# A change to a kernel

A Trainium2 kernel in raw Bass. Each change is traced through the code before it is run; then its result is given, and at the end why.

## The inputs

From the reference program:

~~~python
kernel_name = 'mk_conv_seq_d1_conv_nchw512_1da565'
_drawn_inputs = setup_inputs
def setup_inputs(seed: int = 0):
    np.random.seed(seed)
    _w = jnp.asarray
    def _rec_inputs():
        import jax
        import jax.numpy as jnp
        _gk = jax.random.key(seed)
        x = 7.22e-05 + 1 * jax.random.normal(jax.random.fold_in(_gk, 1), (16, 512, 32, 32), jnp.float32)
        return x
    x = _rec_inputs()
    def _L0_conv_setup():
        import jax, jax.numpy as jnp
        import numpy as np
        NUM_HEADS = 8
        NUM_GROUPS = 32
        EPS = 1e-05
        def group_norm(x, w, b):
            B, C, H, W = x.shape
            xg = x.reshape(B, NUM_GROUPS, -1)
            mean = xg.mean(axis=-1, keepdims=True)
            var = xg.var(axis=-1, keepdims=True)
            xg = (xg - mean) * jax.lax.rsqrt(var + EPS)
            return xg.reshape(B, C, H, W) * w[None, :, None, None] + b[None, :, None, None]
        key = jax.random.key(seed)
        ks = jax.random.split(key, 3)
        B, C, H, W = (16, 512, 32, 32)
        x = jax.random.normal(ks[0], (B, C, H, W), dtype=jnp.float32)
        norm_w = jnp.ones((C,), jnp.float32)
        norm_b = jnp.zeros((C,), jnp.float32)
        qkv_w = jax.random.normal(ks[1], (3 * C, C), dtype=jnp.float32) * C ** (-0.5)
        qkv_b = jnp.zeros((3 * C,), jnp.float32)
        proj_w = jax.random.normal(ks[2], (C, C), dtype=jnp.float32) * C ** (-0.5)
        proj_b = jnp.zeros((C,), jnp.float32)
        return {'x': x, 'norm_w': norm_w, 'norm_b': norm_b, 'qkv_w': qkv_w, 'qkv_b': qkv_b, 'proj_w': proj_w, 'proj_b': proj_b}
    _L0_conv_all = _L0_conv_setup()
    _L0_conv_in = {k: v for k, v in _L0_conv_all.items() if k in ('norm_w', 'norm_b', 'qkv_w', 'qkv_b', 'proj_w', 'proj_b', )}
    del _L0_conv_all
    return {
        "x": x,
        "L0_conv_norm_w": _L0_conv_in["norm_w"],
        "L0_conv_norm_b": _L0_conv_in["norm_b"],
        "L0_conv_qkv_w": _L0_conv_in["qkv_w"],
        "L0_conv_qkv_b": _L0_conv_in["qkv_b"],
        "L0_conv_proj_w": _L0_conv_in["proj_w"],
        "L0_conv_proj_b": _L0_conv_in["proj_b"],
    }
def setup_inputs(seed=0):
    import zlib
    import numpy as np
    out = dict(_drawn_inputs(seed))
    spreads = {'L0_conv_norm_w': (1.0, 0.2),
     'L0_conv_norm_b': (0.0, 0.1),
     'L0_conv_qkv_b': (0.0, 0.1),
     'L0_conv_proj_b': (0.0, 0.1)}
    factors = {}
    for name, (base, spread) in spreads.items():
        noise = np.random.default_rng([zlib.crc32(name.encode()), seed]).standard_normal(out[name].shape)
        drawn = base * np.exp(spread * noise) if base else spread * noise
        out[name] = jnp.asarray(drawn.astype(out[name].dtype))
    for name, factor in factors.items():
        out[name] = (out[name] * factor).astype(out[name].dtype)
    return out
~~~

## The kernel

This version passes the check below. Parts that the changes do not touch are left out, as marked.

~~~python
from contextlib import ExitStack
import numpy as np
import concourse.bass as bass
from concourse import mybir
ALU = mybir.AluOpType
ACT = mybir.ActivationFunctionType
AX_X = mybir.AxisListType.X
F32 = mybir.dt.float32
F16 = mybir.dt.float16
P = 128
GROUPS = 32
EPS = 1e-5
TINY = 1e-30
P_SHIFT = 6.0 * float(np.log(2.0))
M_SCALE = 64.0
INV_SCALE = 4096.0
def ds(start, size):
    return bass.ds(start, size)
def build_attention_block(nc, x, norm_w, norm_b, qkv_w, qkv_b, proj_w, proj_b, ident_in, group_in, out):
    B, C, H, W = x.shape
    L = H * W
    HEADS = 8
    D = C // HEADS
    CT = C // P
    LT = L // P
    PAIRS = HEADS // 2
    T = B * PAIRS
    HALF = L // 2
    UNITS = LT
    ROWS = 3 * C + C
    RT = ROWS // P
    SCALE = float(D) ** -0.5
    assert D == 64 and HALF == 512 and CT == 4 and LT == 8 and PAIRS == CT
    Q0, Q1, K0, K1, V0, V1, O0, O1 = range(8)
    def side_uses(t):
        return 6 + 6 * t if isinstance(t, int) and t < PAIRS else 8 * t - 2
    EARLY_TILE = {3: 1, 4: 3, 5: 5, 6: 6}
    LATE_TILE = {2: 0, 3: 2, 4: 4, 6: 7}
    x_tiles = x.rearrange("b (t p) h w -> (b t) p (h w)", p=P)
    out_tiles = out.rearrange("b (t p) h w -> (b t) p (h w)", p=P)
    value_rows = nc.dram_tensor("value_rows", [2, C], F32, kind="Internal").ap()
    with ExitStack() as ctx:
        def sb(name, shape, dt=F32):
            return ctx.enter_context(nc.sbuf_tensor(name, shape, dt))
        def sem(name):
            return ctx.enter_context(nc.semaphore(name))
        def sems(name):
            return [sem(f"{name}{i}") for i in range(2)]
        w_hi = sb("w_hi", [P, CT, ROWS], F16)
        w_lo = sb("w_lo", [P, CT, ROWS], F16)
        h_hi = sb("h_hi", [P, 2 * CT, L], F16)
        h_lo = sb("h_lo", [P, 2 * CT, L], F16)
        o_hi = sb("o_hi", [P, 2 * PAIRS, L], F16)
        o_lo = sb("o_lo", [P, 2 * PAIRS, L], F16)
        x_norm = sb("x_norm", [P, L])
        x_res = [sb(f"x_res{i}", [P, HALF]) for i in range(2)]
# ... lines 57 to 76 left out
        ident16 = sb("ident16", [P, P], F16)
        group_mean = sb("group_mean", [P, P])
        ones = sb("ones", [P, 2])
        neg_max = [sb(f"neg_max{i}", [P, LT]) for i in range(2)]
# ... lines 81 to 95 left out
        stats = sb("stats", [P, 2, 6])
        mean_var = sb("mean_var", [P, 2])
        g_mean = sb("g_mean", [P, 1])
        dev = sb("dev", [P, 1])
        dev2 = sb("dev2", [P, 1])
        spread = sb("spread", [P, 1])
        var_eps = sb("var_eps", [P, 1])
# ... lines 103 to 106 left out
        def w_row(t):
            return row_homes[t // 8][:, (t % 8) * C : (t % 8 + 1) * C]
        rows = o_pair[:].rearrange("p a l -> p (a l)").rearrange("p (r c) -> p r c", r=4)
        NORM_W, NORM_B, V_BIAS, V_SCALE = range(4)
        score = [ctx.enter_context(nc.psum_tensor(f"score{i}", [P, 2, HALF], F32)) for i in range(2)]
        maxes = ctx.enter_context(nc.psum_tensor("maxes", [P, L], F32))
        pv = ctx.enter_context(nc.psum_tensor("pv", [P, HALF], F32))
        side = ctx.enter_context(nc.psum_tensor("side", [P, HALF], F32))
# ... lines 115 to 128 left out
        s_gmean = sem("s_gmean")
        s_dve = sem("s_dve")
        s_spread = sem("s_spread")
        s_gvar = sem("s_gvar")
        s_vareps = sem("s_vareps")
# ... lines 134 to 138 left out
        s_side_free = sem("s_side_free")
# ... lines 140 to 173 left out
        s_denom = sem("s_denom")
# ... lines 175 to 182 left out
        def steps(eng, pair, flush):
            pair(0, before=False, after=True, qkv=True, norm=True, proj=False)
            for t in range(1, PAIRS):
                pair(t, before=True, after=True, qkv=True, norm=True, proj=False)
            with eng.Fori(PAIRS, T - PAIRS - 1) as t:
                pair(t, before=True, after=True, qkv=True, norm=True, proj=True)
            with eng.Fori(T - PAIRS - 1, T - 1) as t:
                pair(t, before=True, after=True, qkv=True, norm=False, proj=True)
            pair(T - 1, before=True, after=False, qkv=False, norm=False, proj=True)
            flush()
        def proj_uses(t, after_qkv):
            return side_uses(t) + (6 if after_qkv else 0)
        LAST_USES = side_uses(T - 1) + 2
        @block.sync
        def _(sp):
            def wait_passed(semaphore, value):
                sp.wait_ge(semaphore, value)
                sp.sem_inc(s_passed["sp"], 1)
# ... lines 201 to 205 left out
            sp.dma_start(ident[:], ident_in).then_inc(s_setup_in, 16)
            sp.dma_start(group_mean[:], group_in).then_inc(s_setup_in, 16)
            qkv_rows = qkv_w.rearrange("(t p) c -> p t c", p=P)
            sp.dma_start(row_homes[0].rearrange("p (t c) -> p t c", c=C), qkv_rows[:, 0:8, :]).then_inc(s_w_in, 16)
# ... lines 210 to 219 left out
            def load_x(m):
                sp.dma_start(x_norm[:], x_tiles[ds(m, 1), :, :].rearrange("a p l -> p (a l)")).then_inc(s_xn, 16)
# ... lines 222 to 225 left out
            def load_scores(par):
                r = slice(D * par, D * par + D)
                sp.dma_start(q_a[par][0:D, :], qk[r, 0, 0, :]).then_inc(s_load_a[par], 16)
                sp.dma_start(k_a[par][0:D, :], qk[r, 0, 1, :]).then_inc(s_load_a[par], 16)
                sp.dma_start(q_a[par][D:P, :], qk[r, 1, 0, :]).then_inc(s_load_a[par], 16)
                sp.dma_start(k_a[par][D:P, :], qk[r, 0, 1, :]).then_inc(s_load_a[par], 16)
                sp.dma_start(q_b[par][0:D, :], qk[r, 0, 0, :]).then_inc(s_load_b[par], 16)
                sp.dma_start(k_b[par][0:D, :], qk[r, 1, 1, :]).then_inc(s_load_b[par], 16)
            def load_values(par):
                sp.dma_start(v_head[par][:], v_new[:, par, :, :]).then_inc(s_load_v[par], 16)
            def shift(g, par):
                r = slice(D * par, D * par + D)
                for qh in range(2):
                    wait_passed(s_oraw, 2 * g + qh + 1)
                    cols = slice(qh * HALF, (qh + 1) * HALF)
                    sp.dma_start(o_sum[r, cols], o_raw[qh][0:D, :]).then_inc(s_oshift[qh], 16)
                    sp.dma_start(o_part[r, cols], o_raw[qh][D:P, :]).then_inc(s_oshift[qh], 16)
            def load_residual(t):
                wait_passed(s_yx, 2 + 2 * (t - PAIRS))
                for qh in range(2):
                    sp.dma_start(x_res[qh][:], x_tiles[ds(t - PAIRS, 1), :, qh * HALF : (qh + 1) * HALF].rearrange("a p l -> p (a l)")).then_inc(s_res[qh], 16)
            def store(t):
                for qh in range(2):
                    wait_passed(s_yx, 2 + 2 * (t - PAIRS) + qh + 1)
                    sp.dma_start(out_tiles[ds(t - PAIRS, 1), :, qh * HALF : (qh + 1) * HALF].rearrange("a p l -> p (a l)"), y_tile[qh][:]).then_inc(s_out[qh], 16)
# ... lines 251 to 253 left out
            load_values(0)
            def pair(t, before, after, qkv, norm, proj):
                g = 2 * t
                if before:
                    wait_passed(s_exp, UNITS * g)
                load_scores(1)
                if before:
                    wait_passed(s_pfree, 4 + UNITS * g)
                load_values(1)
                if norm:
                    wait_passed(s_hlo, t + CT + 1)
                    load_x(t + CT + 1)
# ... lines 266 to 269 left out
                if after:
                    wait_passed(s_qklo, 2 + 4 * (t + 2))
                    wait_passed(s_exp, UNITS * (g + 1))
                    load_scores(0)
                wait_passed(s_olo, t + 1)
                wait_passed(s_ohi, t + 1)
                shift(g, 0)
                if after:
                    wait_passed(s_vlo, 2 * (t + 2))
                    wait_passed(s_pfree, 4 + UNITS * (g + 1))
                    load_values(0)
                if proj:
                    store(t)
            def flush():
                shift(HEADS * B - 1, 1)
                with sp.Fori(T, T + PAIRS) as t:
                    load_residual(t)
                    store(t)
            steps(sp, pair, flush)
            for i in range(2):
                sp.wait_ge(s_out[i], 16 + 16 * T)
        @block.tensor
        def _(pe):
            pe.wait_ge(s_setup_in, 16 * 6)
            for t in range(RT):
                pe.wait_ge(s_wrow, t + 1)
                if t >= 2:
                    pe.wait_ge(s_wlo, t - 1)
                for c in range(CT):
                    mm = pe.transpose(score[t % 2][:, 0, c * P : (c + 1) * P], w_row(t)[:, c * P : (c + 1) * P], ident[:])
                mm.then_inc(s_wt, 1)
            pe.wait_ge(s_wlo, RT)
            pe.wait_ge(s_consts, 1)
            def group_product(m):
                pe.wait_ge(s_stats, m + 1)
                pe.matmul(maxes[:, 0:1], group_mean[:], mean_var[:, 0:1], start=True, stop=True).then_inc(s_gmean, 1)
            def group_spread(m):
                pe.wait_ge(s_spread, m + 1)
                pe.matmul(maxes[:, 1:2], group_mean[:], spread[:], start=True, stop=True).then_inc(s_gvar, 1)
            for m in range(CT + 1):
                group_product(m)
                group_spread(m)
            def half_of_products(w0, rhs_hi, rhs_lo, slot, qh, part):
                cols = slice(qh * HALF, (qh + 1) * HALF)
                for c in range(2 * part, 2 * part + 2):
                    r_hi, r_lo = (r[:, ds(slot + c, 1), cols].rearrange("p a l -> p (a l)") for r in (rhs_hi, rhs_lo))
                    pe.matmul(side[:], w_hi[:, c, ds(w0, P)], r_hi, start=(c == 0), stop=False)
                    pe.matmul(side[:], w_hi[:, c, ds(w0, P)], r_lo, start=False, stop=False)
                    mm = pe.matmul(side[:], w_lo[:, c, ds(w0, P)], r_hi, start=False, stop=(c == CT - 1))
                return mm
            def value_products(pair_of, slot, vh, part):
                for lt in range(4 * vh + 2 * part, 4 * vh + 2 * part + 2):
                    dst = side[:, (lt % 4) * P : (lt % 4 + 1) * P]
                    for c in range(CT):
                        hh, hl = (h[:, ds(slot + c, 1), lt * P : (lt + 1) * P].rearrange("p a l -> p (a l)") for h in (h_hi, h_lo))
                        wh, wl = (w[:, c, ds(2 * C + P * pair_of, P)] for w in (w_hi, w_lo))
                        pe.matmul(dst, hh, wh, start=(c == 0), stop=False)
                        pe.matmul(dst, hh, wl, start=False, stop=False)
                        mm = pe.matmul(dst, hl, wh, start=False, stop=(c == CT - 1))
                return mm
            def side_product(uses, target, group, part):
                if part == 0:
                    pe.wait_ge(s_side_free, uses + group + 1)
                slot = CT * ((target // CT) % 2) if isinstance(target, int) else CT * ((target >> 2) & 1)
                of = target % CT if isinstance(target, int) else target & 3
                if group in (V0, V1):
                    mm = value_products(of, slot, group - V0, part)
                elif group in (O0, O1):
                    mm = half_of_products(3 * C + P * of, o_hi, o_lo, slot, group - O0, part)
                else:
                    mm = half_of_products((C if group >= K0 else 0) + P * of, h_hi, h_lo, slot, group % 2, part)
                if part == 1:
                    mm.then_inc(s_side_full, 1)
            def max_tile(g, par, t):
                if t == 0:
                    pe.wait_ge(s_load_a[par], 64 * (g // 2 + 1) if isinstance(g, int) else 64 * (g >> 1) + 64)
                else:
                    pe.wait_ge(s_maxed, LT * g + t)
                for half in range(2):
                    mm = pe.matmul(maxes[:, half * HALF : (half + 1) * HALF], q_a[par][:, t * P : (t + 1) * P],
                                   k_a[par][:, half * HALF : (half + 1) * HALF], start=True, stop=True)
                mm.then_inc(s_max, 1)
            def max_rows(g, par):
                pe.wait_ge(s_mcols, g + 1)
                for t in range(LT):
                    mm = pe.matmul(maxes[0:2, t * P : (t + 1) * P], neg_max_parts[par][:, t, :], ident16[:], start=True, stop=True)
                mm.then_inc(s_mrow, 1)
            def scores(t, par, j):
                g = 2 * t + par
                qh, kp = divmod(j, 4)
                if j == 0:
                    pe.wait_ge(s_load_b[par], 32 * (t + 1))
                    pe.wait_ge(s_mrows, g + 1)
                pe.wait_ge(s_free[j % 2], UNITS // 2 * g + j // 2 + 1)
                cols = slice(qh * HALF, (qh + 1) * HALF)
                for i in range(2):
                    keys = slice((2 * kp + i) * P, (2 * kp + i + 1) * P)
                    pe.matmul(score[j % 2][:, i, :], k_a[par][:, keys], q_a[par][:, cols], start=True, stop=False)
                    mm = pe.matmul(score[j % 2][:, i, :], k_b[par][0 : D + 2, keys], q_b[par][0 : D + 2, cols], start=False, stop=True)
                mm.then_inc(s_full[j % 2], 1)
            def values(g, par, j):
                kp = j % 4
                if j == 0:
                    pe.wait_ge(s_load_v[par], 16 * (g // 2 + 1) if isinstance(g, int) else 16 * (g >> 1) + 16)
                if kp == 0 and not (isinstance(g, int) and g == 0 and j == 0):
                    pe.wait_ge(s_oraw, 2 * g + j // 4)
                pe.wait_ge(s_plo, 4 + UNITS * g + j + 1)
                for i in range(2):
                    v = v_head[par][:, 2 * kp + i, :]
                    pe.matmul(pv[:], v, p_hi[j % 4][:, i, :], start=(kp == 0 and i == 0), stop=False)
                    mm = pe.matmul(pv[:], v, p_lo[j % 4][:, i, :], start=False, stop=(kp == 3 and i == 1))
                mm.then_inc(s_pfree, 1)
            def softmax_sums(g, par):
                pe.wait_ge(s_acc, 2 * (g + 1))
                for t in range(LT):
                    mm = pe.matmul(maxes[:, 8 + t : 9 + t], key_sums[2 * par + t // 4][:, (t % 4) * P : (t % 4 + 1) * P], ones[:, 0:1],
                                   start=True, stop=True)
                mm.then_inc(s_z, 1)
            def inverse_rows(g):
                pe.wait_ge(s_invparts, g + 1)
                for t in range(LT):
                    for part in range(2):
                        mm = pe.matmul(maxes[:, t * P : (t + 1) * P], inv_parts[:, part, t : t + 1].to_broadcast([P, P]), ident16[:],
                                       start=(part == 0), stop=(part == 1))
                mm.then_inc(s_invrow, 1)
            pe.wait_ge(s_hlo, CT)
            for group in range(6):
                for part in range(2):
                    side_product(0, 0, group, part)
            pe.wait_ge(s_hlo, CT + 1)
            for t in range(LT):
                max_tile(0, 0, t)
            max_rows(0, 0)
            def pair(t, before, after, qkv, norm, proj):
                for par in range(2):
                    g = 2 * t + par
                    previous = before or par == 1
                    following = after or par == 0
                    for j in range(UNITS):
                        scores(t, par, j)
                        if j == 0 and par == 1 and norm:
                            group_product(t + CT + 1)
                        if j == 1 and par == 1 and norm:
                            group_spread(t + CT + 1)
                        if j >= 2:
                            values(g, par, j - 2)
                        elif previous:
                            values(g - 1, 1 - par, UNITS - 2 + j)
                        if j == 2 and previous:
                            inverse_rows(g - 1)
                        if following and j in EARLY_TILE:
                            max_tile(g + 1, 1 - par, EARLY_TILE[j])
                        if j == UNITS - 1 and following:
                            max_rows(g + 1, 1 - par)
                        group = (UNITS * par + j) // 2
                        if group in (Q0, V0) and j == 0 and qkv:
                            pe.wait_ge(s_hlo, CT * ((t + 1) >> 2) + CT)
                            pe.sem_inc(s_passed["pe"], 1)
                        if group < O0 and qkv:
                            side_product(side_uses(t), t + 1, group, j % 2)
                        if group >= O0 and proj:
                            if group == O0 and j % 2 == 0:
                                pe.wait_ge(s_olo, 1 + t)
                                pe.wait_ge(s_ohi, 1 + t)
                            side_projection(t, group, j % 2, qkv)
                        if following and j in LATE_TILE:
                            if LATE_TILE[j] == 0 and previous:
                                pe.wait_ge(s_denom, g)
                            max_tile(g + 1, 1 - par, LATE_TILE[j])
                        if j == 1 and par == 1 and norm:
                            pe.wait_ge(s_vareps, t + CT + 2)
                        if j == 1 and previous:
                            softmax_sums(g - 1, 1 - par)
            def side_projection(t, group, part, after_qkv):
                uses = proj_uses(t, after_qkv) - O0
                side_product(uses, t - PAIRS, group, part)
            def flush():
                g = HEADS * B - 1
                for j in range(2):
                    values(g, 1, UNITS - 2 + j)
                softmax_sums(g, 1)
                inverse_rows(g)
                pe.wait_ge(s_olo, 1 + T)
                pe.wait_ge(s_ohi, 1 + T)
                with pe.Fori(0, CT) as c:
                    for group in (O0, O1):
                        for part in range(2):
                            side_product(LAST_USES + 2 * c - O0, T - PAIRS + c, group, part)
            steps(pe, pair, flush)
        @block.scalar
        def _(act):
            for i in range(2):
                act.sem_inc(s_free[i], 1)
            act.sem_inc(s_side_free, 1)
            for t in range(RT):
                act.wait_ge(s_wt, t + 1)
                act.activation(w_hi[:, :, t * P : (t + 1) * P], score[t % 2][:, 0, :].rearrange("p (c r) -> p c r", c=CT),
                               ACT.Copy).then_inc(s_whi, 1)
            def slot_of(m):
                return ds(m % (2 * CT) if isinstance(m, int) else m & (2 * CT - 1), 1)
            def normed_high(m):
                act.wait_ge(s_xnorm, m + 1)
                act.sem_inc(s_passed["act"], 1)
                act.activation(h_hi[:, slot_of(m), :].rearrange("p a l -> p (a l)"), x_norm[:], ACT.Copy).then_inc(s_hhi, 1)
            for m in range(CT + 1):
                normed_high(m)
            def side_out(uses, target, group):
                act.wait_ge(s_side_full, uses + group + 1)
                if group in (V0, V1):
                    vh = group - V0
                    if not (isinstance(target, int) and target == 0):
                        act.wait_ge(s_load_v[1], 16 * target)
                    act.activation(v_new[:, :, 4 * vh : 4 * vh + 4, 0:D], side[:].rearrange("p (t n d) -> p n t d", t=4, n=2),
                                   ACT.Copy).then_inc(s_vhi, 1)
                    return
                of = target % CT if isinstance(target, int) else target & 3
                column = ds((PAIRS if group >= K0 else 0) + of, 1)
                act.wait_ge(s_qklo, 4 * target + group + 1)
                act.sem_inc(s_passed["act"], 1)
                act.activation(qk_full[group % 2][:], side[:], ACT.Identity, bias=qk_bias[:, column],
                               scale=qk_scale[:, column]).then_inc(s_qkfull, 1)
                act.wait_ge(s_qkfull, 4 * target + group + 1)
                act.sem_inc(s_side_free, 1)
            def projected(uses, t, qh):
                act.wait_ge(s_side_full, uses + qh + 1)
                act.wait_ge(s_out[qh], 16 + 16 * (t - PAIRS))
                act.sem_inc(s_passed["act"], 1)
                r = 3 * CT + (t % CT if isinstance(t, int) else t & 3)
                act.activation(y_tile[qh][:], side[:], ACT.Identity, bias=bias[:, ds(r, 1)], scale=row_scale[:, ds(r, 1)]).then_inc(s_y, 1)
                act.wait_ge(s_y, 2 * (t - PAIRS) + qh + 1)
                act.sem_inc(s_side_free, 1)
            def exponentials(t, par, j):
                g = 2 * t + par
                u = UNITS * g + j
                act.wait_ge(s_full[j % 2], UNITS // 2 * g + j // 2 + 1)
                act.wait_ge(s_plo, u + 1)
                act.wait_ge(s_keysum, u + 1)
                act.activation(prob[j % 4], score[j % 2][:], ACT.Exp, bias=exp_bias[:, 0:1], scale=SCALE).then_inc(s_exp, 1)
                act.wait_ge(s_exp, u + 1)
                act.sem_inc(s_free[j % 2], 1)
                act.wait_ge(s_pfree, u + 1)
                act.activation(p_hi[j % 4], prob[j % 4], ACT.Copy).then_inc(s_phi, 1)
            def max_rows(g, par):
                act.wait_ge(s_mrow, g + 1)
                act.activation(q_b[par][D : D + 2, :], maxes[0:2, :], ACT.Copy).then_inc(s_mrows, 1)
            def output(g, qh):
                act.wait_ge(s_pfree, 4 + 4 * (2 * g + qh + 1))
                act.wait_ge(s_oshift[qh], 32 * g + 32)
                act.activation(o_raw[qh][:], pv[:], ACT.Copy).then_inc(s_oraw, 1)
            def denominators(g, par):
                act.wait_ge(s_invrow, g + 1)
                if par == 0:
                    act.wait_ge(s_omul, g // 2 + 1 if isinstance(g, int) else (g >> 1) + 1)
                r = slice(D * par, D * par + D)
                act.activation(denom[r, :], maxes[r, :], ACT.Copy, scale=1.0 / INV_SCALE).then_inc(s_denom, 1)
            def output_high(q):
                act.wait_ge(s_omul, 1 + q + 1)
                act.sem_inc(s_passed["act"], 1)
                act.activation(o_hi[:, slot_of(q), :].rearrange("p a l -> p (a l)"), o_sum, ACT.Copy).then_inc(s_ohi, 1)
            for group in range(6):
                side_out(0, 0, group)
            max_rows(0, 0)
            def pair(t, before, after, qkv, norm, proj):
                for par in range(2):
                    g = 2 * t + par
                    previous = before or par == 1
                    following = after or par == 0
                    for j in range(UNITS):
                        exponentials(t, par, j)
                        if j == 1 and previous:
                            output(g - 1, 1)
                        if j == 2 and previous:
                            denominators(g - 1, 1 - par)
                        if j == 5:
                            output(g, 0)
                        if par == 0 and j == 5 and before:
                            output_high(t - 1)
                        if par == 1 and j == 3 and norm:
                            normed_high(t + CT + 1)
                        if j == UNITS - 1 and following:
                            max_rows(g + 1, 1 - par)
                        group = (UNITS * par + j) // 2
                        if j % 2 == 1:
                            if group < O0 and qkv:
                                side_out(side_uses(t), t + 1, group)
                            if group >= O0 and proj:
                                projected(proj_uses(t, qkv), t, group - O0)
            def flush():
                g = HEADS * B - 1
                output(g, 1)
                denominators(g, 1)
                output_high(T - 1)
                with act.Fori(0, CT) as c:
                    for qh in range(2):
                        projected(LAST_USES + 2 * c, T + c, qh)
            steps(act, pair, flush)
        @block.vector
        def _(dve):
            chain = [0]
            def link(ins):
                chain[0] += 1
                ins.then_inc(s_setup_v, 1)
                dve.wait_ge(s_setup_v, chain[0])
            dve.sem_inc(s_plo, 4)
            dve.sem_inc(s_qklo, 2)
            dve.sem_inc(s_yx, 2)
# ... lines 576 to 583 left out
            def fold(t, bias_row, scale_row):
                link(dve.tensor_tensor_reduce(denom[:, 0:C], w_row(t), rows[:, bias_row, :], 1.0, 0.0,
                                              ALU.mult, ALU.add, bias_w[:, t : t + 1]))
                link(dve.tensor_tensor(w_row(t), w_row(t), rows[:, scale_row, :], ALU.mult))
                link(dve.tensor_reduce(row_max[:, t : t + 1], w_row(t), AX_X, ALU.max, apply_absolute_value=True))
            def scale_rows(t0, t1, with_bias):
                r = slice(t0, t1)
                link(dve.tensor_tensor(bias[:, r], bias_w[:, r], bias_in[:, r], ALU.add))
                if with_bias:
                    link(dve.tensor_scalar(bias_abs[:, r], bias[:, r], -1.0, None, ALU.mult))
                    link(dve.tensor_tensor(bias_abs[:, r], bias_abs[:, r], bias[:, r], ALU.max))
                    link(dve.tensor_tensor(row_max[:, r], row_max[:, r], bias_abs[:, r], ALU.max))
                link(dve.tensor_scalar(row_scale[:, r], row_max[:, r], TINY, None, ALU.max))
                link(dve.reciprocal(row_inv[:, r], row_scale[:, r]))
            def low_rows(t):
                dve.wait_ge(s_whi, t + 1)
                dve.tensor_tensor(w_lo[:, :, t * P : (t + 1) * P], score[t % 2][:, 0, :].rearrange("p (c r) -> p c r", c=CT),
                                  w_hi[:, :, t * P : (t + 1) * P], ALU.subtract).then_inc(s_wlo, 1)
            def split_rows(t0, t1):
                for t in range(t0, t1):
                    dve.tensor_scalar(w_row(t), w_row(t), row_inv[:, t : t + 1], None, ALU.mult).then_inc(s_wrow, 1)
                    if t > t0:
                        low_rows(t - 1)
                low_rows(t1 - 1)
            for t in range(3 * CT):
                fold(t, NORM_B, NORM_W)
            scale_rows(0, 2 * CT, True)
            scale_rows(2 * CT, 3 * CT, False)
            dve.sem_inc(s_vscale, 1)
            link(dve.tensor_tensor(qk_scale[:, 0:PAIRS], row_scale[:, 0:PAIRS], row_scale[:, PAIRS : 2 * PAIRS], ALU.mult))
            link(dve.memset(qk_scale[:, PAIRS:], 1.0))
            link(dve.tensor_tensor(qk_bias[:, 0:PAIRS], bias[:, 0:PAIRS], row_scale[:, PAIRS : 2 * PAIRS], ALU.mult))
            link(dve.tensor_tensor(qk_bias[:, PAIRS:], bias[:, PAIRS : 2 * PAIRS], row_inv[:, PAIRS : 2 * PAIRS], ALU.mult))
            split_rows(0, 3 * CT)
            dve.wait_ge(s_vscale_in, 32)
            for t in range(3 * CT, RT):
                fold(t, V_BIAS, V_SCALE)
            scale_rows(3 * CT, RT, False)
            split_rows(3 * CT, RT)
            def statistics(m):
                dve.wait_ge(s_xn, 16 * (m + 1))
                for half in range(2):
                    dve.bn_stats(stats[:, half, :], x_norm[:, half * HALF : (half + 1) * HALF]).then_inc(s_bn, 1)
                dve.wait_ge(s_bn, 2 * (m + 1))
                dve.sem_inc(s_passed["dve"], 1)
                dve.bn_aggr(mean_var[:], stats[:].rearrange("p a s -> p (a s)")).then_inc(s_stats, 1)
            def spreads(m):
                dve.wait_ge(s_gmean, m + 1)
                dve.tensor_copy(g_mean[:], maxes[:, 0:1]).then_inc(s_dve, 1)
                dve.wait_ge(s_dve, 3 * m + 1)
                dve.tensor_tensor(dev[:], mean_var[:, 0:1], g_mean[:], ALU.subtract).then_inc(s_dve, 1)
                dve.wait_ge(s_dve, 3 * m + 2)
                dve.tensor_tensor(dev2[:], dev[:], dev[:], ALU.mult).then_inc(s_dve, 1)
                dve.wait_ge(s_dve, 3 * m + 3)
                dve.tensor_tensor(spread[:], dev2[:], mean_var[:, 1:2], ALU.add).then_inc(s_spread, 1)
            def variance(m):
                dve.wait_ge(s_gvar, m + 1)
                dve.tensor_scalar(var_eps[:], maxes[:, 1:2], EPS, None, ALU.add).then_inc(s_vareps, 1)
            def normalise(m):
                dve.wait_ge(s_rstd, m + 1)
                dve.tensor_scalar(x_norm[:], x_norm[:], g_mean[:], rstd[:], ALU.subtract, ALU.mult).then_inc(s_xnorm, 1)
            for m in range(CT + 1):
                statistics(m)
                spreads(m)
                variance(m)
                normalise(m)
            def side_low(target, group):
                if group in (V0, V1):
                    vh = group - V0
                    new = v_new[:, :, 4 * vh : 4 * vh + 4, :]
                    dve.wait_ge(s_vhi, 2 * target + vh + 1)
                    dve.tensor_tensor(new[:, :, :, D : 2 * D], side[:].rearrange("p (t n d) -> p n t d", t=4, n=2),
                                      new[:, :, :, 0:D], ALU.subtract).then_inc(s_vlo, 1)
                    dve.wait_ge(s_vlo, 2 * target + vh + 1)
                    dve.sem_inc(s_side_free, 1)
                    return
                cols = slice((group % 2) * HALF, (group % 2 + 1) * HALF)
                hi, lo = (qk[:, part, group // K0, cols] for part in range(2))
                if group == Q0 and not (isinstance(target, int) and target == 0):
                    dve.wait_ge(s_load_a[1], 64 * target)
                    dve.wait_ge(s_load_b[1], 32 * target)
                dve.wait_ge(s_qkfull, 4 * target + group + 1)
                dve.tensor_copy(hi, qk_full[group % 2][:]).then_inc(s_qkhi, 1)
                dve.wait_ge(s_qkhi, 4 * target + group + 1)
                dve.tensor_tensor(lo, qk_full[group % 2][:], hi, ALU.subtract).then_inc(s_qklo, 1)
            def add_residual(t, qh):
                dve.wait_ge(s_y, 2 * (t - PAIRS) + qh + 1)
                dve.wait_ge(s_res[qh], 16 * (t - PAIRS) + 16)
                dve.tensor_tensor(y_tile[qh][:], y_tile[qh][:], x_res[qh][:], ALU.add).then_inc(s_yx, 1)
            def reduce_max(g, par, t):
                dve.wait_ge(s_max, LT * g + t + 1)
                dve.tensor_reduce(neg_max[par][:, t : t + 1], maxes[:], AX_X, ALU.max, negate=True).then_inc(s_maxed, 1)
                if t == LT - 1:
                    dve.wait_ge(s_maxed, LT * (g + 1))
                    dve.tensor_scalar(neg_max_scaled[:], neg_max[par][:], 1.0 / M_SCALE, None, ALU.mult).then_inc(s_mscaled, 1)
                    dve.wait_ge(s_mscaled, g + 1)
                    dve.tensor_copy(neg_max_parts[par][:, :, 0], neg_max_scaled[:]).then_inc(s_mhi, 1)
                    dve.wait_ge(s_mhi, g + 1)
                    dve.tensor_tensor(neg_max_parts[par][:, :, 1], neg_max_scaled[:], neg_max_parts[par][:, :, 0],
                                      ALU.subtract).then_inc(s_mcols, 1)
            def low_probabilities(u, j):
                dve.wait_ge(s_phi, u + 1)
                dve.wait_ge(s_pfree, u + 1)
                dve.tensor_tensor(p_lo[j % 4], prob[j % 4], p_hi[j % 4], ALU.subtract).then_inc(s_plo, 1)
            def inverses(g):
                dve.wait_ge(s_z, 2 + g + 1)
                dve.reciprocal(inv[:], maxes[:, 8 : 8 + LT]).then_inc(s_inv, 1)
                dve.wait_ge(s_inv, g + 1)
                dve.tensor_scalar(inv_scaled[:], inv[:], INV_SCALE, None, ALU.mult).then_inc(s_inv_scaled, 1)
                dve.wait_ge(s_inv_scaled, g + 1)
                dve.tensor_copy(inv_parts[:, 0, :], inv_scaled[:]).then_inc(s_invhi, 1)
                dve.wait_ge(s_invhi, g + 1)
                dve.tensor_tensor(inv_parts[:, 1, :], inv_scaled[:], inv_parts[:, 0, :], ALU.subtract).then_inc(s_invparts, 1)
            for group in range(6):
                side_low(0, group)
            for t in range(LT):
                reduce_max(0, 0, t)
            def pair(t, before, after, qkv, norm, proj):
                for par in range(2):
                    g = 2 * t + par
                    previous = before or par == 1
                    following = after or par == 0
                    for j in range(UNITS):
                        if norm and par == 1:
                            if j == 0:
                                spreads(t + CT + 1)
                            if j == 1:
                                variance(t + CT + 1)
                            if j == 3:
                                normalise(t + CT + 1)
                        if j == 2 and previous:
                            inverses(g - 1)
                        if following and j in EARLY_TILE:
                            reduce_max(g + 1, 1 - par, EARLY_TILE[j])
                        low_probabilities(UNITS * g + j, j)
                        if norm and par == 0 and j == 7:
                            statistics(t + CT + 1)
                        group = (UNITS * par + j) // 2
                        if j % 2 == 1:
                            if group < O0 and qkv:
                                side_low(t + 1, group)
                            if group >= O0 and proj:
                                add_residual(t, group - O0)
                        if following and j in LATE_TILE:
                            reduce_max(g + 1, 1 - par, LATE_TILE[j])
            def flush():
                inverses(HEADS * B - 1)
                with dve.Fori(T, T + PAIRS) as t:
                    for qh in range(2):
                        add_residual(t, qh)
            steps(dve, pair, flush)
        @block.gpsimd
        def _(pool):
            pool.sem_inc(s_pfree, 4)
            pool.sem_inc(s_z, 2)
            pool.sem_inc(s_keysum, 4)
            for i in range(2):
                pool.sem_inc(s_oshift[i], 32)
                pool.sem_inc(s_out[i], 16)
            pool.sem_inc(s_omul, 1)
            pool.sem_inc(s_ohi, 1)
            pool.sem_inc(s_olo, 1)
            def slot_of(m):
                return ds(m % (2 * CT) if isinstance(m, int) else m & (2 * CT - 1), 1)
            def inverse_spread(m):
                pool.wait_ge(s_vareps, m + 1)
                pool.tensor_tensor(rstd[:], var_eps[:], minus_half[:], ALU.pow).then_inc(s_rstd, 1)
            def normed_low(m):
                pool.wait_ge(s_hhi, m + 1)
                hi, lo = (h[:, slot_of(m), :].rearrange("p a l -> p (a l)") for h in (h_hi, h_lo))
                pool.tensor_tensor(lo, x_norm[:], hi, ALU.subtract).then_inc(s_hlo, 1)
# ... lines 755 to 758 left out
            ADDS = 7
            def add_keys(g, par, j):
                i, kp = divmod(j, 4)
                w = 2 * g + i
                acc, pr = key_sums[2 * par + i], prob[j % 4]
                pool.wait_ge(s_exp, UNITS * g + j + 1)
                if kp == 0:
                    if i == 0:
                        pool.wait_ge(s_z, g + 1)
                    pool.tensor_tensor(acc[:], pr[:, 0, :], pr[:, 1, :], ALU.add).then_inc(s_pool, 1)
                    pool.wait_ge(s_pool, ADDS * w + 1)
                else:
                    for k in range(2):
                        pool.tensor_tensor(acc[:], acc[:], pr[:, k, :], ALU.add).then_inc(s_pool, 1)
                        pool.wait_ge(s_pool, ADDS * w + 2 * kp + k)
                pool.sem_inc(s_keysum, 1)
                if kp == 3:
                    pool.sem_inc(s_acc, 1)
            def merge(q):
                for qh in range(2):
                    pool.wait_ge(s_oshift[qh], 32 + 64 * (q + 1))
                pool.tensor_tensor(o_sum, o_sum, o_part, ALU.add).then_inc(s_oadd, 1)
            def divide(q):
                pool.wait_ge(s_oadd, q + 1)
                pool.wait_ge(s_denom, 2 * (q + 1))
                pool.tensor_tensor(o_sum, o_sum, denom[:], ALU.mult).then_inc(s_omul, 1)
            def output_low(q):
                pool.wait_ge(s_ohi, 1 + q + 1)
                hi, lo = (o[:, slot_of(q), :].rearrange("p a l -> p (a l)") for o in (o_hi, o_lo))
                pool.tensor_tensor(lo, o_sum, hi, ALU.subtract).then_inc(s_olo, 1)
            def pair(t, before, after, qkv, norm, proj):
                for par in range(2):
                    g = 2 * t + par
# ... lines 792 to 805 left out
            def flush():
                merge(T - 1)
                divide(T - 1)
                output_low(T - 1)
            steps(pool, pair, flush)
_INS = ["x", "L0_conv_norm_w", "L0_conv_norm_b", "L0_conv_qkv_w", "L0_conv_qkv_b", "L0_conv_proj_w", "L0_conv_proj_b"]
def kernel(**inputs):
# ... lines 813 to 823 left out
    for name in _INS + list(constants):
        a = _np.ascontiguousarray(inputs[name] if name in inputs else constants[name])
        arrays[f"in_{name}"] = a
        args.append(nc.dram_tensor(f"in_{name}", a.shape, _mybir.dt.from_np(a.dtype), kind="ExternalInput").ap())
    y = nc.dram_tensor("out_y", inputs["x"].shape, _mybir.dt.float32, kind="ExternalOutput").ap()
# ... lines 829 to 832 left out
~~~

## The check

Each version is built for the chip and then run in the instruction-level simulator with its race detector on. The run must end, and the outputs must be finite and agree with the reference within bounds. A version can fail by a data race, a semaphore race, a deadlock, NaN or inf, wrong values, a read of memory that it has not written, or a refusal by the build. The simulator fills memory that was never written with NaN and refuses most reads of bytes that still belong to an earlier tile.

## Change 1, to the kernel above

~~~diff
--- before.py
+++ after.py
@@ -34,8 +34,8 @@
     Q0, Q1, K0, K1, V0, V1, O0, O1 = range(8)
     def side_uses(t):
         return 6 + 6 * t if isinstance(t, int) and t < PAIRS else 8 * t - 2
-    EARLY_TILE = {3: 1, 4: 3, 5: 5, 6: 6}
-    LATE_TILE = {2: 0, 3: 2, 4: 4, 6: 7}
+    EARLY_TILE = {2: 0, 3: 1, 4: 3, 5: 4, 6: 6}
+    LATE_TILE = {3: 2, 5: 5, 6: 7}
     x_tiles = x.rearrange("b (t p) h w -> (b t) p (h w)", p=P)
     out_tiles = out.rearrange("b (t p) h w -> (b t) p (h w)", p=P)
     value_rows = nc.dram_tensor("value_rows", [2, C], F32, kind="Internal").ap()
@@ -302,13 +302,14 @@
             pe.wait_ge(s_consts, 1)
             def group_product(m):
                 pe.wait_ge(s_stats, m + 1)
-                pe.matmul(maxes[:, 0:1], group_mean[:], mean_var[:, 0:1], start=True, stop=True).then_inc(s_gmean, 1)
+                pe.matmul(side[:, 0:1], group_mean[:], mean_var[:, 0:1], start=True, stop=True).then_inc(s_gmean, 1)
             def group_spread(m):
                 pe.wait_ge(s_spread, m + 1)
-                pe.matmul(maxes[:, 1:2], group_mean[:], spread[:], start=True, stop=True).then_inc(s_gvar, 1)
+                pe.matmul(side[:, 1:2], group_mean[:], spread[:], start=True, stop=True).then_inc(s_gvar, 1)
             for m in range(CT + 1):
                 group_product(m)
                 group_spread(m)
+            pe.wait_ge(s_vareps, CT + 1)
             def half_of_products(w0, rhs_hi, rhs_lo, slot, qh, part):
                 cols = slice(qh * HALF, (qh + 1) * HALF)
                 for c in range(2 * part, 2 * part + 2):
@@ -406,22 +407,31 @@
                     previous = before or par == 1
                     following = after or par == 0
                     for j in range(UNITS):
-                        scores(t, par, j)
-                        if j == 0 and par == 1 and norm:
-                            group_product(t + CT + 1)
-                        if j == 1 and par == 1 and norm:
-                            group_spread(t + CT + 1)
-                        if j >= 2:
-                            values(g, par, j - 2)
-                        elif previous:
-                            values(g - 1, 1 - par, UNITS - 2 + j)
-                        if j == 2 and previous:
+                        if j == 0:
+                            if previous:
+                                values(g - 1, 1 - par, UNITS - 2)
+                            scores(t, par, j)
+                        else:
+                            scores(t, par, j)
+                            if j >= 2:
+                                values(g, par, j - 2)
+                            elif previous:
+                                values(g - 1, 1 - par, UNITS - 1)
+                        if j == 1 and previous:
                             inverse_rows(g - 1)
+                        group = (UNITS * par + j) // 2
+                        if norm and group in (V0, V1) and j % 2 == 0:
+                            pe.wait_ge(s_side_free, side_uses(t) + group + 1)
+                            (group_product if group == V0 else group_spread)(t + CT + 1)
                         if following and j in EARLY_TILE:
+                            if EARLY_TILE[j] == 0 and previous:
+                                pe.wait_ge(s_denom, g)
                             max_tile(g + 1, 1 - par, EARLY_TILE[j])
-                        if j == UNITS - 1 and following:
-                            max_rows(g + 1, 1 - par)
-                        group = (UNITS * par + j) // 2
+                        if norm and group in (V0, V1) and j % 2 == 0:
+                            if group == V0:
+                                pe.wait_ge(s_dve, 3 * (t + CT + 1) + 1)
+                            else:
+                                pe.wait_ge(s_vareps, t + CT + 2)
                         if group in (Q0, V0) and j == 0 and qkv:
                             pe.wait_ge(s_hlo, CT * ((t + 1) >> 2) + CT)
                             pe.sem_inc(s_passed["pe"], 1)
@@ -433,12 +443,10 @@
                                 pe.wait_ge(s_ohi, 1 + t)
                             side_projection(t, group, j % 2, qkv)
                         if following and j in LATE_TILE:
-                            if LATE_TILE[j] == 0 and previous:
-                                pe.wait_ge(s_denom, g)
                             max_tile(g + 1, 1 - par, LATE_TILE[j])
-                        if j == 1 and par == 1 and norm:
-                            pe.wait_ge(s_vareps, t + CT + 2)
-                        if j == 1 and previous:
+                        if j == UNITS - 1 and following:
+                            max_rows(g + 1, 1 - par)
+                        if j == 0 and previous:
                             softmax_sums(g - 1, 1 - par)
             def side_projection(t, group, part, after_qkv):
                 uses = proj_uses(t, after_qkv) - O0
@@ -538,14 +546,12 @@
                         exponentials(t, par, j)
                         if j == 1 and previous:
                             output(g - 1, 1)
-                        if j == 2 and previous:
+                        if j == 1 and previous:
                             denominators(g - 1, 1 - par)
                         if j == 5:
                             output(g, 0)
                         if par == 0 and j == 5 and before:
                             output_high(t - 1)
-                        if par == 1 and j == 3 and norm:
-                            normed_high(t + CT + 1)
                         if j == UNITS - 1 and following:
                             max_rows(g + 1, 1 - par)
                         group = (UNITS * par + j) // 2
@@ -554,6 +560,8 @@
                                 side_out(side_uses(t), t + 1, group)
                             if group >= O0 and proj:
                                 projected(proj_uses(t, qkv), t, group - O0)
+                        if par == 1 and j == 3 and norm:
+                            normed_high(t + CT + 1)
             def flush():
                 g = HEADS * B - 1
                 output(g, 1)
@@ -629,7 +637,7 @@
                 dve.bn_aggr(mean_var[:], stats[:].rearrange("p a s -> p (a s)")).then_inc(s_stats, 1)
             def spreads(m):
                 dve.wait_ge(s_gmean, m + 1)
-                dve.tensor_copy(g_mean[:], maxes[:, 0:1]).then_inc(s_dve, 1)
+                dve.tensor_copy(g_mean[:], side[:, 0:1]).then_inc(s_dve, 1)
                 dve.wait_ge(s_dve, 3 * m + 1)
                 dve.tensor_tensor(dev[:], mean_var[:, 0:1], g_mean[:], ALU.subtract).then_inc(s_dve, 1)
                 dve.wait_ge(s_dve, 3 * m + 2)
@@ -638,7 +646,7 @@
                 dve.tensor_tensor(spread[:], dev2[:], mean_var[:, 1:2], ALU.add).then_inc(s_spread, 1)
             def variance(m):
                 dve.wait_ge(s_gvar, m + 1)
-                dve.tensor_scalar(var_eps[:], maxes[:, 1:2], EPS, None, ALU.add).then_inc(s_vareps, 1)
+                dve.tensor_scalar(var_eps[:], side[:, 1:2], EPS, None, ALU.add).then_inc(s_vareps, 1)
             def normalise(m):
                 dve.wait_ge(s_rstd, m + 1)
                 dve.tensor_scalar(x_norm[:], x_norm[:], g_mean[:], rstd[:], ALU.subtract, ALU.mult).then_inc(s_xnorm, 1)
@@ -704,28 +712,27 @@
                     previous = before or par == 1
                     following = after or par == 0
                     for j in range(UNITS):
-                        if norm and par == 1:
-                            if j == 0:
-                                spreads(t + CT + 1)
-                            if j == 1:
-                                variance(t + CT + 1)
-                            if j == 3:
-                                normalise(t + CT + 1)
-                        if j == 2 and previous:
+                        if norm and par == 1 and j == 0:
+                            spreads(t + CT + 1)
+                        if j == 1 and previous:
                             inverses(g - 1)
+                        if norm and par == 1 and j == 2:
+                            variance(t + CT + 1)
                         if following and j in EARLY_TILE:
                             reduce_max(g + 1, 1 - par, EARLY_TILE[j])
                         low_probabilities(UNITS * g + j, j)
-                        if norm and par == 0 and j == 7:
-                            statistics(t + CT + 1)
+                        if following and j in LATE_TILE:
+                            reduce_max(g + 1, 1 - par, LATE_TILE[j])
                         group = (UNITS * par + j) // 2
                         if j % 2 == 1:
                             if group < O0 and qkv:
                                 side_low(t + 1, group)
                             if group >= O0 and proj:
                                 add_residual(t, group - O0)
-                        if following and j in LATE_TILE:
-                            reduce_max(g + 1, 1 - par, LATE_TILE[j])
+                        if norm and par == 0 and j == 7:
+                            statistics(t + CT + 1)
+                        if norm and par == 1 and j == 3:
+                            normalise(t + CT + 1)
             def flush():
                 inverses(HEADS * B - 1)
                 with dve.Fori(T, T + PAIRS) as t:
~~~

### Trace

1. The diff, hunk by hunk.
 - Tile tables: tile 0 becomes early at j=2, and tiles 2, 5 and 7 are late at j=3, 5 and 6.
 - PE group products: the output moves from `maxes[:, 0:1]`/`[:, 1:2]` to `side`, with a new setup wait on `s_vareps`.
 - PE `pair`: `values(g-1,·,6)` goes ahead of `scores(0)`; `inverse_rows` to j=1; `softmax_sums` to j=0; group products to par 1, j=0 and j=2, with waits on `s_side_free`, `s_dve` and `s_vareps`; `max_rows` after the side product.
 - ACT: `denominators` to j=1; `normed_high` after `side_out`.
 - DVE: reads of `side` replace reads of `maxes`; `inverses` to j=1, `variance` to j=2, late reductions before `side_low`, `statistics` and `normalise` last.

2. Tile order. In program order PE issues j2:0, j3:1,2, j4:3, j5:4,5, j6:6,7. DVE reduces in the same order. `max_tile` waits `s_maxed >= LT*g + t`, so tile 5 needs reduction 4. DVE does that in its j=5 early slot, before its late slot for tile 5. Tile 3 at PE j=4 needs reduction 2, which follows `low_probabilities` 3; that needs exp 3, whose scores are already issued. Consistent.

3. Setup use of `side`. Can `group_product(m+1)` collide with DVE reading `side[:, 1:2]` in `variance(m)`? It waits `s_stats >= m+2`. DVE reaches that only after `normalise(m)`, which waits `s_rstd >= m+1`; Pool increments that after waiting `s_vareps`, the completion of `variance(m)`. `group_spread` waits `s_spread`, behind the `s_dve` waits after the copy. After m=4, `pe.wait_ge(s_vareps, CT + 1)` holds the first Q0 product until the last read. That wait needs only loads, DVE, Pool and ACT's `normed_high`, which precede ACT's `side_out`. Closed.

4. The loop's new write into `side`. Does `group_product` strike a live K1 product? Groups are `(8*par + j)//2`, so V0 is par 1, j=0. The wait is `side_uses(t) + 4 + 1`: at t=0, 11, which is initial 1 + six initial groups + Q0, Q1, K0, K1. At t=4, 8*4-2 = 30 gives 35 = 1 + 6 + 24 + 4. At the last norm trip t=T-6=58, 462+5 = 467 also counts 1+6+24+54*8+4 = 467. The K1 increment follows ACT's wait on `s_qkfull`, so its PSUM read has completed.

5. Does the V0 product overwrite column 0 before DVE copies it? PE waits `s_dve >= 3*(t+CT+1)+1`. Each m adds three to `s_dve`, and the first is the copy; t=0 gives 16 after 15 setup increments. All come from DVE, separated by waits, so one increment meets the value. For V1 the wait 12 at t=0 adds V0's release, made by DVE after `s_vlo`. `group_spread` then writes column 1, and PE waits `s_vareps >= t+CT+2` before the V1 product. The Trainium skill's PSUM page says a first matmul clears the bits over the whole bank and quadrants it writes. V0's accumulation ended with its part 1 at j=1, and V1 starts later, so no open group is lost.

6. Can those waits hang? `group_product` at PE par 1 j=0 needs `statistics` at DVE par 0 j=7. That needs probability 7 and side group K1, all of whose PE work was issued in par 0. `p_lo` 7 needs values only through 3, because `s_pfree` starts at 4. `x_norm` comes from SP's `load_x` in this pair, waiting the previous pair's `s_hlo`. DVE `spreads` is next in its queue. `group_spread` at j=2 needs `spread` from j=0 and V0's release from DVE j=1; the DVE steps between need `inverses`, supplied by PE j=0. `variance` precedes reduction 0, as `group_spread` precedes `max_tile` 0. No cycle.

7. Pool's `pair` body is left out, including where it calls `inverse_spread` and `normed_low`. The printed `s_keysum` offset of 4 lets exps run four units past Pool's adds, so exps through j=3 need only adds through par 0 j=7. The unseen placement cannot be settled further.

8. `normed_high` after `side_out(V1)`: `normalise` now follows DVE's `side_low(V1)`, which waits `s_vhi`. ACT produces that first in the new order. Keeping `normed_high` ahead would have closed a cycle; the move removes it.

9. Does `softmax_sums` at j=0 write `maxes[:, 8:16]` while ACT still reads the max rows? Its PE predecessor `scores(t, par, 0)` waits `s_mrows >= g+1`, the completion of that read. It also waits `s_acc >= 2g`, met by Pool adds of the previous head, whose scores are already issued. Pool's waits lying between are left out in part; none printed needs PE work later than that point.

10. `inverse_rows` at j=1 overwrites the same columns. It waits `s_invparts >= g`, and DVE sets that after the reciprocal's completion through `s_inv`, `s_inv_scaled` and `s_invhi`. ACT `denominators` at j=1 follows `output(g-1, 1)`, which needs `values` 7; PE issues that before `inverse_rows`. Then `max_tile` 0 at j=2 waits `s_denom >= g`. The wait moved with the tile. At t=0, par 0 there is no previous head, and the `s_mrows` wait of `scores` covers the bank.

11. `denom` rows: an even head's write still waits `s_omul >= t+1`, from `divide(t-1)`. `output_high(t-1)` at par 0 j=5 already needs that, so ACT reaching par 1 j=1 has passed it. The odd head's rows were last read by `divide(t-2)`, covered by ACT's earlier wait.

12. `values` 6 before `scores(0)`: it waits `s_plo` for unit 6, whose exp and split need nothing that PE issues from the next head's `scores(0)` on. Unit 7 follows scores 1, and `values(g,0)` at j=2 still waits `s_oraw >= 2g`, so `pv` is evacuated. Flush issues units 6 and 7 of the last head once.

13. `max_rows` on PE after the side product at j=7: ACT waits `s_mrow` before `side_out` 7, while part 1 of that product needs no wait. `s_mcols` comes from reduction 7 at DVE j=6. No circular wait.

14. Legality and the values computed: `side` is PSUM, written by PE and read by DVE with one PSUM input. Same products, same columns, same dtype.

15. Weighing: no fault was found in the printed lines. The riskiest new access is `group_product` into `side` between K1 and V0; it is closed before by the `s_side_free` wait and after by `pe.wait_ge(s_dve, 3 * (t + CT + 1) + 1)`. Pool's omitted order is the residual doubt. The forecast is a pass.

Verdict before the run: it passes the check (chance of passing: 86 in 100).

### Result

The version passed the check.

## Why change 1 passed

A near version deadlocked:

~~~text
DeadlockException: Deadlock detected!
simulate(): machine quiescent with 23 timeline(s) still parked — deadlock:
  Core 0: DVE waits for ACT, ACT waits for DVE.
  The program has branches, so an instruction said to be still to come may never run.
  Core 0: DVE is stuck at I-7717 (TensorTe
~~~

From that version to this one:

~~~diff
--- before.py
+++ after.py
@@ -553,6 +553,4 @@
                         if par == 0 and j == 5 and before:
                             output_high(t - 1)
-                        if par == 1 and j == 3 and norm:
-                            normed_high(t + CT + 1)
                         if j == UNITS - 1 and following:
                             max_rows(g + 1, 1 - par)
@@ -563,4 +561,6 @@
                             if group >= O0 and proj:
                                 projected(proj_uses(t, qkv), t, group - O0)
+                        if par == 1 and j == 3 and norm:
+                            normed_high(t + CT + 1)
             def flush():
                 g = HEADS * B - 1
~~~

The riskiest place is pair par 1, j=3. Group is (8+3)//2 = 5, V1, when `norm` and `qkv` hold. DVE runs `side_low`, which waits `s_vhi` (`2 * target + vh + 1`, 4 at t=0), then `normalise`, which signals `s_xnorm`. ACT supplies `s_vhi` in `side_out` and consumes `s_xnorm` in `normed_high` (`act.wait_ge(s_xnorm, m + 1)`, 6 at t=0). Placing `normed_high` after `side_out` keeps the two queues in step.

In the near version `normed_high` came first: ACT waited for `normalise`, behind DVE's `side_low`, which waited for the `side_out` queued behind `normed_high`. The message, "DVE waits for ACT, ACT waits for DVE", with DVE stuck at a `TensorTe...` I-7717, fits the subtract in `side_low`; that this is the instruction is likely, the message being cut off. Only that move differs between the two versions.

The rule comes from the code: each engine's waits block what follows in its own stream. The new `side` accesses are closed by `s_side_free`, the `s_dve` wait and the `s_vareps` wait. The pass settles nothing about the chip (not run).

The trace in hindsight. The forecast was right. Step 8 decided it, naming the cycle that the near run then showed. Recounted: T = 64, so the last norm trip is 58; 8*58-2+5 = 467 = 1+6+24+432+4; at t=0 the waits are 11, 12 on `s_side_free` and 16 on `s_dve`. Step 7 rested on Pool's left-out `pair`, and step 9 in part; the pass settles for the simulator that Pool's order does not hang or race there.

To carry over. When one engine's step is moved behind a wait on a second engine, check that the second engine issues the awaited step before any step that waits on the moved one.
